# A change to a kernel

A Trainium2 kernel in raw Bass. Each change is traced through the code before it is run; then its result is given, and at the end why.

## The inputs

From the reference program:

~~~python
kernel_name = 'mk_gnn_ffn_d2_gnn_r16_6b0e25'
~~~

The reference program's inputs, by name, type and shape:

~~~text
x: float32 [1250, 768]
src: int32 [40000]
dst: int32 [40000]
L0_gnn_W1s: float32 [768, 768]
L0_gnn_b1s: float32 [768]
L0_gnn_W1d: float32 [768, 768]
L0_gnn_b1d: float32 [768]
L0_gnn_attn1: float32 [8, 96]
L0_gnn_ln1_w: float32 [768]
L0_gnn_ln1_b: float32 [768]
L0_gnn_Wos: float32 [768, 768]
L0_gnn_bos: float32 [768]
L0_gnn_Wod: float32 [768, 768]
L0_gnn_bod: float32 [768]
L0_gnn_attno: float32 [1, 768]
L0_gnn_lno_w: float32 [768]
L0_gnn_lno_b: float32 [768]
L0_ffn_phi: float32 [768, 32, 32]
L0_ffn_scale: float32 [1]
L0_ffn_w1: float32 [32, 768, 192]
L0_ffn_b1: float32 [32, 192]
L0_ffn_w2: float32 [32, 192, 768]
L0_ffn_b2: float32 [32, 768]
L1_gnn_W1: float32 [768, 768]
L1_gnn_b1: float32 [768]
L1_gnn_W2: float32 [768, 768]
L1_gnn_b2: float32 [768]
L1_ffn_router_w: float32 [768, 8]
L1_ffn_router_b: float32 [8]
L1_ffn_w1: float32 [8, 768, 1152]
L1_ffn_b1: float32 [8, 1152]
L1_ffn_w2: float32 [8, 1152, 768]
L1_ffn_b2: float32 [8, 768]
~~~

## The kernel

This version passes the check below. Parts that the changes do not touch are left out, as marked.

~~~python
from contextlib import ExitStack
import concourse.bass as bass
from concourse import mybir
ALU = mybir.AluOpType
ACT = mybir.ActivationFunctionType
AX = mybir.AxisListType
F32 = mybir.dt.float32
I32 = mybir.dt.int32
U32 = mybir.dt.uint32
FR = mybir.dt.float32r
F16, BF16 = mybir.dt.float16, mybir.dt.bfloat16
P = 128
NODES, D = 1250, 768
NB = -(-NODES // P)
ROWS = NB * P
LAST = NODES - (NB - 1) * P
KD = D // P
EDGES = 40000
WIDE = 8
WIDE_GROUPS = -(-EDGES // (P * WIDE))
WIDE_VISITS = WIDE_GROUPS + NB - 1
TILES = WIDE_GROUPS * WIDE
TQ = TILES // 4
NEAR = P // 2
NEAR_BLOCKS = -(-NODES // NEAR)
NEAR_VISITS = -(-EDGES // P) + NEAR_BLOCKS - 1
VQ = NEAR_VISITS // 4
PAIR_VISITS = -(-EDGES // (2 * P)) + NB - 1
NONE = -5.0
LENT = NB - 1
HALF = D // 2
NEG = -1.0e30
NO_NODE = 4096
HEADS = 8
BANK = 512
ds = bass.ds
def bcast(ap, axis, n):
    new = ap.unsqueeze(axis)
    shape = list(new.shape)
    shape[axis] = n
    return new.broadcast_to(shape)
class Chain:
    def __init__(self, eng, sem):
        self.eng, self.sem, self.base, self.i, self.per, self.n = eng, sem, 0, None, 0, 0
# ... lines 45 to 51 left out
    def __call__(self, ins):
        ins.then_inc(self.sem, 1)
        self.n += 1
        at = self.base + self.n
        self.eng.wait_ge(self.sem, at if self.i is None else self.i * self.per + at)
        return ins
class Scope(ExitStack):
# ... lines 59 to 66 left out
    def sb(self, name, shape, dt=F32):
        return self.enter_context(self.nc.sbuf_tensor(f"{self.name}_{name}", shape, dt))
    def ps(self, name, shape):
        return self.enter_context(self.nc.psum_tensor(f"{self.name}_{name}", shape, F32))
    def sem(self, name):
        self.sems.append(self.nc.alloc_semaphore(f"{self.name}_{name}"))
        return self.sems[-1]
def head_width(heads):
    he = D // heads + 3
    while heads * he % 4:
        he += 1
    return he
def blk(t, b):
    return t[:, ds(b, 1), :].squeeze(1)
def layer_norms(nc, dve, chain, H, X, W, weight=None, bias=None, row=None):
# ... lines 82 to 86 left out
        last = nc.vector.bn_aggr(W.mv[:, b, :], W.st[:, b])
    chain(last)
    chain(nc.vector.tensor_scalar(W.val[:], W.mv[:, :, 1:2].squeeze(2), 1e-5, None, ALU.add))
# ... lines 90 to 99 left out
        last = nc.vector.tensor_scalar(H[:, b, :], X[:, b, 0:D], W.mv[:, b, 0:1], W.rstd[:, b:b + 1], ALU.subtract, ALU.mult)
# ... lines 101 to 124 left out
def setup(nc, R, x, src, dst):
    LISTS = ((1, 6, NEAR_VISITS), (2, 7, PAIR_VISITS), (WIDE, 7, WIDE_VISITS))
    with Scope(nc, "set") as c:
# ... lines 128 to 133 left out
        steps = c.sb("steps", [P, NEAR_VISITS])
        visit_no = c.sb("visit_no", [VQ, 4])
        before = [c.sb(f"before{n}", [TQ, 4, visits], BF16) for n, (_, _, visits) in enumerate(LISTS)]
        ones, onesb = c.sb("ones", [P, P]), c.sb("onesb", [P, P], BF16)
        near_hot, pair_hot = c.sb("near_hot", [TQ, 4, NEAR_VISITS]), c.sb("pair_hot", [TQ, 4, PAIR_VISITS, 2])
# ... lines 139 to 142 left out
        blocks = c.sb("blocks", [1, NEAR_VISITS])
# ... lines 144 to 146 left out
        psN, psP, psD = c.ps("near_src", [P, BANK]), c.ps("pair_src", [P, BANK]), c.ps("pair_dst", [P, BANK])
        psL = c.ps("near_dst", [P, 4, P])
        near_u, pair_u = psU[:, 0:NEAR_VISITS], psU[:, NEAR_VISITS:NEAR_VISITS + PAIR_VISITS]
# ... lines 150 to 152 left out
        s_gi, s_id, s_iota, s_cast, s_v = (c.sem(n) for n in ("gi", "ident", "iota", "cast", "v"))
        s_before, s_units, s_hot, s_lists, s_local = (c.sem(n) for n in ("before", "units", "hot", "listed", "local"))
# ... lines 155 to 173 left out
        def _(pool):
# ... lines 175 to 177 left out
            nc.gpsimd.iota(steps[:], [[1, NEAR_VISITS]], 0, 0, **lax).then_inc(s_iota, 1)
# ... lines 179 to 182 left out
            nc.gpsimd.affine_select(out=R.ident[:], in_=ones[:], compare_op=ALU.is_equal, fill=0.0, base=0,
                                    pattern=[[-1, P]], channel_multiplier=1).then_inc(s_id, 1)
        @block.vector
        def _(dve):
# ... lines 187 to 196 left out
            firsts = rows[:, 1, :, 0:1].squeeze(2)
            for n, (tiles, bits, visits) in enumerate(LISTS):
# ... lines 199 to 225 left out
            for u, visits, to in ((near_u, NEAR_VISITS, R.near_block), (pair_u, PAIR_VISITS, R.pair_block), (wide_u, WIDE_VISITS, R.wide_block)):
# ... lines 227 to 236 left out
            nc.vector.tensor_copy(R.near_src[:], psN[:, 0:NEAR_VISITS])
            chain(nc.vector.tensor_scalar(R.valid[:], local[:], 0.0, None, ALU.is_ge))
            chain(nc.vector.scalar_tensor_tensor(out=R.valid[:], in0=local[:], scalar=float(NEAR - 1), in1=R.valid[:], op0=ALU.is_le, op1=ALU.mult))
            own = R.ends[:, 0, :, 1:P + 1]
            chain(nc.vector.scalar_tensor_tensor(out=own, in0=local[:], scalar=-NONE, in1=R.valid[:], op0=ALU.add, op1=ALU.mult))
            chain(nc.vector.tensor_scalar(own, own, NONE, None, ALU.add))
# ... lines 243 to 253 left out
        def _(pe):
            for n, (u, visits) in enumerate(((near_u, NEAR_VISITS), (pair_u, PAIR_VISITS), (wide_u, WIDE_VISITS))):
# ... lines 256 to 267 left out
            for q in range(4):
                last = nc.tensor.matmul(psN[:, 0:NEAR_VISITS], rowsf[:, 0, q, :], near_hot[:, q, :], start=(q == 0), stop=(q == 3))
# ... lines 270 to 275 left out
            for j in range(2):
                for q in range(4):
                    last = nc.tensor.transpose(turned[:, j, q, 0:TQ], rowsf[:, j, q, :], R.ident[0:TQ, 0:TQ])
            last.then_inc(s_lists, 1)
def norm_rows(nc, R, name, l2=False):
    with Scope(nc, name) as c:
# ... lines 282 to 286 left out
        def _(act):
            square_roots(nc, act, W, W.val, W.root)
            if l2:
                for b in range(NB):
                    act.wait_ge(s_row, b + 1)
                    nc.scalar.activation(sq[:, b, :], R.H[:, b, :], ACT.Square, accum_out=W.sq[:, b:b + 1]).then_inc(s_sum, 1)
# ... lines 293 to 304 left out
def project(nc, R, name, weights, table, biases, attn, heads):
    hd, he = D // heads, head_width(heads)
    width = heads * he
    with Scope(nc, name) as c:
        w = [c.sb("w0", [P, KD, D]), R.X[:, 0:KD, :]]
        bias = [c.sb(f"bias{j}", [P, D]) for j in range(2)]
        at = c.sb("attn", [P, D])
        rows = c.sb("rows", [P, D])
        rowsT = [c.sb(f"rowsT{s}", [P, KD, P]) for s in range(2)]
        out, dest = c.sb("out", [P, width]), c.sb("dest", [P, D])
        high_, low_ = (c.sb(x, [P, width], FR) for x in ("high", "low"))
# ... lines 316 to 319 left out
        s_rows, s_turn, s_turned, s_mm, s_taken, s_out, s_store = (c.sem(x) for x in ("rows", "turn", "turned", "mm", "taken", "out", "store"))
# ... lines 321 to 323 left out
        def _(sp):
            for j in range(2):
                for k in range(KD):
                    sp.dma_start(w[j][:, k, :], weights[j][k * P:(k + 1) * P, :]).then_inc(s_w[j], 16)
                if j == 0:
                    for n in range(2):
                        sp.dma_start(bias[n][:], biases[n].partition_broadcast(P)).then_inc(s_b, 16)
                    sp.dma_start(at[:], attn.partition_broadcast(P)).then_inc(s_b, 16)
                    sp.wait_ge(s_w[0], 16 * KD)
            with sp.Fori(0, NB) as b:
                sp.wait_ge(s_out, b + 1)
                sp.dma_start(table[ds(b * P, P), :], out[:]).then_inc(s_store, 16)
            sp.wait_ge(s_store, 16 * (1 + NB))
        @block.gpsimd
        def _(pool):
            for b in range(NB):
                pool.wait_ge(s_parts, b + 1)
                for h in range(2):
                    own, other = slice(h * NEAR, (h + 1) * NEAR), slice((1 - h) * NEAR, (2 - h) * NEAR)
                    nc.gpsimd.dma_start(R.fd[own, b * 2 + h, :], high_[own]).then_inc(s_moved, 16)
                    nc.gpsimd.dma_start(R.fd[other, b * 2 + h, :], low_[own]).then_inc(s_moved, 16)
# ... lines 345 to 347 left out
        def _(act):
# ... lines 349 to 352 left out
            with act.Fori(0, NB // 2) as i:
                for s in range(2):
                    b = i * 2 + s
                    act.wait_ge(s_turn, b + 1)
                    nc.scalar.copy(rows[:], blk(R.H, b)).then_inc(s_rows, 1)
                    act.wait_ge(s_turn, b + 2)
                    act.wait_ge(s_mm, b * 4 + 4)
                    nc.scalar.copy(rowsT[s][:].rearrange("p (a k) q -> p a (k q)", a=2), psT[s][:, :, 0:HALF]).then_inc(s_turned, 1)
        @block.vector
        def _(dve):
            chain = Chain(dve, s_v)
            dve.sem_inc(s_mm, 8)
            dve.sem_inc(s_taken, 4)
            def byhead(t):
                return t.rearrange("p (h e) -> p h e", h=heads)
            outs = byhead(out[:])
            nc.vector.memset(outs[:, :, hd:hd + 1], 1.0)
            if he > hd + 3:
                nc.vector.memset(outs[:, :, hd + 3:he], 0.0)
            for r in (high_, low_):
                cols = byhead(r[:].bitcast(F32))
                nc.vector.memset(cols[:, :, hd:hd + 1], 0.0)
                if he > hd + 3:
                    nc.vector.memset(cols[:, :, hd + 3:he], 0.0)
            dve.wait_ge(s_b, 48)
            def linear(low, rows, to):
                for h in range(heads):
                    last = nc.vector.scalar_tensor_tensor(out=low[:, h, 0:hd].bitcast(F32), in0=rows(h), scalar=0.2, in1=at[:, h * hd:(h + 1) * hd],
                                                          op0=ALU.mult, op1=ALU.mult, accum_out=to(h))
                return chain(last)
            with dve.Fori(0, NB) as b:
                chain.loop(b, 6)
                dve.wait_ge(s_store, b * 16 + 16)
                dve.wait_ge(s_free, b + 1)
                high, low = byhead(high_[:]), byhead(low_[:])
                hh = max(1, heads // 2)
                for a in range(2):
                    cut = slice(a * HALF, (a + 1) * HALF)
                    dve.wait_ge(s_mm, b * 4 + a + 9)
                    o = outs[:, a * hh:(a + 1) * hh, 0:hd] if heads > 1 else outs[:, :, cut]
                    p, q = (t.rearrange("p (h e) -> p h e", h=hh) for t in (psO[0][:, a, 0:HALF], bias[0][:, cut]))
                    nc.vector.tensor_tensor(o, p, q, ALU.add).then_inc(s_taken, 1)
                dve.wait_ge(s_taken, b * 4 + 6)
                linear(low, lambda h: outs[:, h, 0:hd], lambda h: outs[:, h, hd + 1:hd + 2])
                nc.vector.tensor_scalar(outs[:, :, hd + 2:hd + 3], outs[:, :, hd + 1:hd + 2], -1.0, None, ALU.mult).then_inc(s_out, 1)
                for a in range(2):
                    cut = slice(a * HALF, (a + 1) * HALF)
                    dve.wait_ge(s_mm, b * 4 + a + 11)
                    nc.vector.tensor_tensor(dest[:, cut], psO[1][:, a, 0:HALF], bias[1][:, cut], ALU.add).then_inc(s_taken, 1)
                dve.wait_ge(s_taken, b * 4 + 8)
                linear(low, lambda h: dest[:, h * hd:(h + 1) * hd], lambda h: lin[:, h, :])
                nc.vector.tensor_copy(high[:, :, hd + 1:hd + 2], lin[:])
                chain(nc.vector.tensor_copy(high[:, :, 0:hd], byhead(dest[:])))
                nc.vector.tensor_tensor(low[:, :, hd + 1:hd + 2], lin[:], high[:, :, hd + 1:hd + 2].bitcast(F32), ALU.subtract)
                chain(nc.vector.tensor_tensor(low[:, :, 0:hd], byhead(dest[:]), high[:, :, 0:hd].bitcast(F32), ALU.subtract))
                for r in (high, low):
                    chain(nc.vector.tensor_scalar(r[:, :, hd + 2:hd + 3], r[:, :, hd + 1:hd + 2].bitcast(F32), -1.0, None, ALU.mult))
                dve.sem_inc(s_parts, 1)
            chain.end(NB)
        @block.tensor
        def _(pe):
            def turn(b, s):
                pe.wait_ge(s_rows, b + 1)
                pe.wait_ge(s_turned, b + 1)
                for k in range(KD):
                    last = nc.tensor.transpose(psT[s][:, k // 3, (k % 3) * P:(k % 3 + 1) * P], rows[:, k * P:(k + 1) * P], R.ident[:])
                last.then_inc(s_turn, 1)
            def multiply(b, s):
                pe.wait_ge(s_turned, b + 3)
                for j in range(2):
                    pe.wait_ge(s_w[j], 16 * KD)
                    for a in range(2):
                        pe.wait_ge(s_taken, b * 4 + j * 2 + a + 1)
                        for k in range(KD):
                            last = nc.tensor.matmul(psO[j][:, a, 0:HALF], rowsT[s][:, k, :], w[j][:, k, a * HALF:(a + 1) * HALF],
                                                    start=(k == 0), stop=(k == KD - 1))
                        last.then_inc(s_mm, 1)
            turn(0, 0)
            with pe.Fori(0, NB // 2 - 1) as i:
                turn(i * 2 + 1, 1)
                multiply(i * 2, 0)
                turn(i * 2 + 2, 0)
                multiply(i * 2 + 1, 1)
            turn(NB - 1, 1)
            multiply(NB - 2, 0)
            multiply(NB - 1, 1)
def logits(nc, R, name, fs, attn, heads):
    hd, he = D // heads, head_width(heads)
    width = heads * he
# ... lines 442 to 449 stand in the diff
        g = R.X[:, 0:LENT, :].rearrange("p b d -> p (b d)")[:, 0:RING * width].rearrange("p (n d) -> p n d", n=RING)
        dsts, away = c.sb("dsts", [P, 2, 4 * P]), c.sb("away", [P, 2, 4 * P])
        one = c.sb("one", [P, 1])
        spread = c.sb("spread", [P, 2, 4, P], FR)
        zr = c.sb("zr", [P, 2, width])
        psZ = [c.ps(f"psZ{k}", [P, 2, BANK]) for k in range(4)]
# ... lines 456 to 462 stand in the diff
            sp.wait_ge(s_one, 1)
            sp.dma_start(at[:].rearrange("p (h e) -> p h e", h=heads)[:, :, 0:hd], attn.rearrange("(h e) -> h e", h=heads).partition_broadcast(P)).then_inc(s_at, 16)
            def load(t, s):
                sp.wait_ge(s_away, t + 1)
                sp.dma_start(dsts[:, s, :], R.near_rows.rearrange("(t k) p -> t (k p)", k=4)[ds(t, 1), :].squeeze(0).partition_broadcast(P)).then_inc(s_d[s], 16)
            with sp.Fori(0, PAIRS) as i:
                for s in range(2):
                    load(i * 2 + s, s)
            load(BATCHES - 1, 0)
        @block.scalar
        def _(act):
            act.sem_inc(s_away, 2)
# ... lines 475 to 480 stand in the diff
                nc.scalar.activation(away[:, s], dsts[:, s, :], ACT.Abs, bias=R.minus_near[:]).then_inc(s_away, 1)
                act.wait_ge(s_mm, t * 4 + 4)
                act.wait_ge(s_away, t + 3)
                nc.scalar.activation(spread[:, s].rearrange("p k e -> p (k e)"), away[:, s], ACT.Relu, scale=-1.0, bias=one[:]).then_inc(s_spread, 1)
            spreads(0, 0, 0)
# ... lines 486 to 503 stand in the diff
            dve.wait_ge(s_at, 16)
            ah = at[:].rearrange("p (h e) -> p h e", h=heads)
# ... lines 506 to 552 stand in the diff
        S = c.sb("S", [VQ, 4, heads, W])
        pen = c.sb("pen", [VQ, 2, 4, heads, W])
        run = c.sb("run", [VQ, 2, heads, W])
        sides = c.sb("sides", [VQ, 4, 4, heads])
        rowsd = c.sb("rowsd", [heads, 4, NEAR_VISITS])
        a = c.sb("a", [heads, 6, NEAR_VISITS])
        seen = c.sb("seen", [heads, 2, NEAR_VISITS])
        carry = c.sb("carry", [heads, 2, NEAR_VISITS])
        psS = c.ps("psS", [P, 2, 4, P])
        psR = c.ps("psR", [heads, 4, BANK])
        psC = c.ps("psC", [P, BANK])
        s_v, s_turn, s_copied, s_side, s_rows, s_carry, s_back = (c.sem(x) for x in ("v", "turn", "copied", "side", "rows", "carry", "back"))
        s_exp, s_exped, s_ret, s_retd = c.sem("exp"), c.sem("exped"), c.sem("ret"), c.sem("retd")
        s_masked = c.sem("masked")
        block = c.enter_context(nc.Block())
        @block.tensor
        def _(pe):
            for q in range(4):
                for h in range(heads):
                    n = q * heads + h
                    if n >= 8 and n % 4 == 0:
                        pe.wait_ge(s_copied, n // 4 - 1)
                    t = nc.tensor.transpose(psS[0:VQ, n // 4 % 2, n % 4, :], R.L[:, h, q * VQ:(q + 1) * VQ], R.ident[:])
                    if n % 4 == 3:
                        t.then_inc(s_turn, 1)
            pe.wait_ge(s_side, 1)
            for j in range(4):
                for q in range(4):
                    last = nc.tensor.transpose(psR[:, j, q * VQ:(q + 1) * VQ], sides[:, q, j, :], R.ident[0:VQ, 0:VQ])
            last.then_inc(s_rows, 1)
            pe.wait_ge(s_carry, 1)
            for j in range(2):
                for q in range(4):
                    last = nc.tensor.transpose(psC[0:VQ, (j * 4 + q) * heads:(j * 4 + q + 1) * heads], carry[:, j, q * VQ:(q + 1) * VQ], R.ident[0:heads, 0:heads])
            last.then_inc(s_back, 1)
            for h in range(heads):
                if h == 0:
                    pe.wait_ge(s_masked, 4)
                if h >= 2:
                    pe.wait_ge(s_retd, h - 1)
                back = psS[:, h % 2, :, :].rearrange("p a b -> p (a b)")
                for q in range(4):
                    lo, hi = (0, 2 * PAIR_VISITS) if q == 0 else (max(0, q * VQ - NEAR_BLOCKS), min(2 * PAIR_VISITS, q * VQ + VQ + 2 * NB))
                    last = nc.tensor.matmul(back[:, lo:hi], S[:, q, h, 1:P + 1], R.turn[:, q, lo:hi], start=(q == 0), stop=(q == 3), skip_group_check=True)
                last.then_inc(s_ret, 1)
        @block.scalar
        def _(act):
            for n in range(heads):
                act.wait_ge(s_turn, n + 1)
                for k in range(4):
                    m = n * 4 + k
                    last = nc.scalar.copy(S[:, m // heads, m % heads, 1:P + 1], psS[0:VQ, n % 2, k, :])
                last.then_inc(s_copied, 1)
            for q in range(4):
                act.wait_ge(s_exp, q + 1)
                nc.scalar.activation(S[:, q, :, 1:P + 1], S[:, q, :, 1:P + 1], ACT.Exp).then_inc(s_exped, 1)
            for h in range(heads):
                act.wait_ge(s_ret, h + 1)
                nc.scalar.copy(R.L[:, h, :], psS[:, h % 2, :, :].rearrange("p a b -> p (a b)")[:, 0:NEAR_VISITS]).then_inc(s_retd, 1)
        @block.gpsimd
        def _(pool):
            for q in range(4):
                pool.wait_ge(s_exped, q + 1)
                w = S[:, q, :, 1:P + 1]
                nc.gpsimd.tensor_tensor(w, w, bcast(R.valid[:, q, :], 1, heads), ALU.mult).then_inc(s_masked, 1)
        @block.vector
        def _(dve):
            chain = Chain(dve, s_v)
            flat = "p h w -> p (h w)"
            def scans():
                for q in range(4):
                    yield q
                    chain(nc.vector.tensor_tensor_scan(run[:, 0].rearrange(flat), pen[:, 0, q].rearrange(flat), S[:, q].rearrange(flat), NEG, ALU.add, ALU.max))
                    chain(nc.vector.tensor_tensor_scan(run[:, 1].rearrange(flat)[:, ::-1], pen[:, 1, q].rearrange(flat)[:, ::-1], S[:, q].rearrange(flat)[:, ::-1], NEG, ALU.add, ALU.max))
                    yield q
            chain(nc.vector.memset(pen[:], 0.0))
            for q in range(4):
                same = run[:, 0, 0, 0:P - 1]
                e = R.ends[:, 0, q]
                chain(nc.vector.tensor_tensor(same, e[:, 2:P + 1], e[:, 1:P], ALU.not_equal))
# ... lines 633 to 644 left out
            for q in it:
                next(it)
                nc.vector.tensor_copy(sides[:, q, 0, :], run[:, 0, :, P:P + 1].squeeze(2))
                chain(nc.vector.tensor_copy(sides[:, q, 1, :], run[:, 1, :, 1:2].squeeze(2)))
            dve.sem_inc(s_side, 1)
            dve.wait_ge(s_rows, 1)
            chain(nc.vector.tensor_copy(rowsd[:], psR[:, :, 0:NEAR_VISITS]))
            last, first, dfirst, dlast = (rowsd[:, j, :] for j in range(4))
            whole, cont, nocont = a[:, 0, :], a[:, 1, :], a[:, 2, :]
            T1 = NEAR_VISITS - 1
            nc.vector.tensor_tensor(whole, dfirst, dlast, ALU.is_equal)
            nc.vector.tensor_tensor(cont[:, 0:T1], dfirst[:, 1:NEAR_VISITS], dlast[:, 0:T1], ALU.is_equal)
            chain(nc.vector.memset(cont[:, T1:NEAR_VISITS], 0.0))
            chain(nc.vector.tensor_scalar(nocont[:, 0:T1], cont[:, 0:T1], -NEG, NEG, ALU.mult, ALU.add))
            nc.vector.tensor_tensor(a[:, 3, 1:NEAR_VISITS], whole[:, 1:NEAR_VISITS], cont[:, 0:T1], ALU.mult)
            nc.vector.tensor_tensor(a[:, 4, 0:NEAR_VISITS], whole, cont, ALU.mult)
# ... lines 661 to 665 left out
            chain(nc.vector.memset(carry[:, 1, T1:NEAR_VISITS], NEG))
            nc.vector.tensor_tensor(carry[:, 0, 1:NEAR_VISITS], seen[:, 0, 0:T1], a[:, 2, 0:T1], ALU.add)
            chain(nc.vector.tensor_tensor(carry[:, 1, 0:T1], seen[:, 1, 1:NEAR_VISITS], a[:, 2, 0:T1], ALU.add))
# ... lines 669 to 679 left out
def aggregate(nc, R, name, table, width, heads=0, count=False, x=None):
    cols = width + bool(count)
    cuts = [(0, width // 2), (width // 2, cols)]
    he = width // heads
    SPLIT = heads == 1
    RING, DEEP = 8, 4
    LOOPS = PAIR_VISITS // DEEP
    TAIL = PAIR_VISITS - LOOPS * DEEP
    with Scope(nc, name) as c:
        g = c.sb("g", [P, RING, cols])
# ... lines 690 to 693 left out
        s_g = [c.sem(f"g{j}") for j in range(RING)]
        s_w = [c.sem(f"w{k}") for k in range(2)]
        s_mm, s_high, s_sel, s_add = c.sem("mm"), c.sem("high"), c.sem("sel"), c.sem("add")
# ... lines 697 to 704 left out
        def _(pool):
            pool.wait_ge(s_zero, 1)
            for n in range(2 * PAIR_VISITS):
                if n >= RING:
                    pool.wait_ge(s_mm, n - RING + 1 + 8)
                nc.gpsimd.indirect_dma_start(
                    out=g[:, n % RING, 0:width], out_offset=None, in_=table,
                    in_offset=bass.IndirectOffsetOnAxis(ap=R.pair_src[:, n:n + 1], axis=0)).then_inc(s_g[n % RING], 16)
        @block.vector
        def _(dve):
            chain = Chain(dve, s_v)
            if count:
                chain(nc.vector.memset(g[:, :, width:cols], 1.0))
# ... lines 718 to 721 left out
            def make(v, j, i):
                dve.wait_ge(s_mm, v * 2 + 2)
                nc.vector.tensor_tensor(sel[:, j], bcast(R.nodes[:, 0:P], 1, 2), bcast(R.pair_dst[:, ds(v * 2, 2)], 2, P), ALU.is_equal).then_inc(s_sel, 1)
                if SPLIT:
                    dve.wait_ge(s_high, v + 1)
                    nc.vector.scalar_tensor_tensor(out=low[:, j % 2, :], in0=g[:, j * 2, :], scalar=R.L[:, 0, ds(v * 2, 1)],
                                                   in1=high[:, j % 2, :].bitcast(F32), op0=ALU.mult, op1=ALU.subtract).then_inc(s_w[0], 1)
                else:
                    rows = g[:, j * 2, 0:width].rearrange("p (h e) -> p h e", h=heads)
                    dve.wait_ge(s_g[j * 2], i * 16 + 16)
                    nc.vector.tensor_tensor(rows, rows, R.L[:, :, ds(v * 2, 1)].broadcast_to([P, heads, he]), ALU.mult).then_inc(s_w[0], 1)
            def add(v, j):
                b = dve.value_load(R.pair_block[0:1, ds(v, 1)], min_val=0, max_val=NB - 1)
                dve.wait_ge(s_add, v * 2 + 8)
                dve.wait_ge(s_mm, v * 2 + 10)
                for a, (lo, hi) in enumerate(cuts):
                    acc = R.acc[:, ds(b, 1), lo:hi].squeeze(1)
                    nc.vector.tensor_tensor(acc, acc, psO[j][:, a, 0:hi - lo], ALU.add).then_inc(s_add, 1)
# ... lines 740 to 750 left out
        def _(act):
            def weigh(v, j, i):
                if SPLIT:
                    act.wait_ge(s_g[j * 2], i * 16 + 16)
                    act.wait_ge(s_mm, v * 2 + 5)
                    nc.scalar.activation(high[:, j % 2, :], g[:, j * 2, :], ACT.Copy, scale=R.L[:, 0, ds(v * 2, 1)]).then_inc(s_high, 1)
                act.wait_ge(s_g[j * 2 + 1], i * 16 + 16)
                for h in range(heads):
                    rows = g[:, j * 2 + 1, h * he:(h + 1) * he]
                    last = nc.scalar.activation(rows, rows, ACT.Copy, scale=R.L[:, h, ds(v * 2 + 1, 1)])
# ... lines 761 to 767 left out
        def _(pe):
            def visit(v, j):
                pe.wait_ge(s_add, v * 2 + 2)
                pe.wait_ge(s_sel, v + 1)
                for k in range(2):
                    pe.wait_ge(s_w[k], v + 1)
                    for a, (lo, hi) in enumerate(cuts):
                        if SPLIT and k == 0:
                            for t, rows in enumerate((high, low)):
                                last = nc.tensor.matmul(psO[j][:, a, 0:hi - lo], sel[:, j, k, :], rows[:, j % 2, lo:hi], start=(t == 0), stop=False)
                        else:
                            last = nc.tensor.matmul(psO[j][:, a, 0:hi - lo], sel[:, j, k, :].bitcast(F32), g[:, j * 2 + k, lo:hi], start=(k == 0), stop=(k == 1))
                    last.then_inc(s_mm, 1)
            with pe.Fori(0, LOOPS) as i:
                for j in range(DEEP):
                    visit(i * DEEP + j, j)
            for j in range(TAIL):
                visit(LOOPS * DEEP + j, j)
def finish_gat(nc, R, name, heads, weight, bias, first):
    hd, he = D // heads, head_width(heads)
    with Scope(nc, name) as c:
# ... lines 789 to 807 left out
        def _(dve):
            chain = Chain(dve, s_v)
            if first:
                chain(nc.vector.tensor_scalar(W.val[:], R.acc[:, :, heads * he:heads * he + 1].squeeze(2), 1.0, None, ALU.add))
            acc = R.acc[:, :, 0:heads * he].rearrange("p b (h e) -> p b h e", h=heads)
# ... lines 813 to 838 left out
def soft_logits(nc, R, name, phi, scale, disp, comb, ph):
    with Scope(nc, name) as c:
# ... lines 841 to 850 left out
        s_rows, s_turn, s_turned, s_mm, s_scaled, s_exp, s_sub = (c.sem(x) for x in ("rows", "turn", "turned", "mm", "scaled", "exp", "sub"))
# ... lines 852 to 858 left out
        def _(dve):
# ... lines 860 to 875 left out
            with dve.Fori(0, NB // 2) as i:
                chain.loop(i, 14)
                for s in range(2):
# ... lines 879 to 885 left out
                    chain(nc.vector.tensor_reduce(rm[:, s:s + 1], gm[:, s].squeeze(2), AX.X, ALU.max))
# ... lines 887 to 897 left out
        def _(act):
# ... lines 899 to 905 left out
            def turn(b, s):
                act.wait_ge(s_turn, b + 1)
                nc.scalar.copy(rows[s][:], blk(R.H, b)).then_inc(s_rows, 1)
                act.wait_ge(s_turn, b + 3)
                act.wait_ge(s_mm, b + 1)
                nc.scalar.copy(rowsT[s][:].rearrange("p (a k) q -> p a (k q)", a=2), psT[s][:, :, 0:HALF]).then_inc(s_turned, 1)
            def exponentials(b, s):
                act.wait_ge(s_sub, b + 1)
                nc.scalar.activation(blk(comb, b), sq[:, s, :], ACT.Exp, bias=rm[:, s:s + 1], accum_out=rs[:, s:s + 1]).then_inc(s_exp, 1)
# ... lines 915 to 926 left out
        def _(pe):
# ... lines 928 to 933 left out
            def turn(b, s):
                pe.wait_ge(s_rows, b + 1)
                for k in range(KD):
                    last = nc.tensor.transpose(psT[s][:, k // 3, (k % 3) * P:(k % 3 + 1) * P], rows[s][:, k * P:(k + 1) * P], R.ident[:])
# ... lines 938 to 954 left out
def soft_slots(nc, R, name, disp, slotsT):
    with Scope(nc, name) as c:
        ps = [c.ps(f"ps{j}", [P, BANK]) for j in range(4)]
        s_mm, s_copy = c.sem("mm"), c.sem("copy")
# ... lines 959 to 970 left out
        def _(act):
            for n in range(2 * KD):
                act.wait_ge(s_mm, n + 1)
                nc.scalar.copy(slotsT[:, n // 2, n % 2 * BANK:(n % 2 + 1) * BANK], ps[n % 4][:]).then_inc(s_copy, 1)
def soft_experts(nc, R, name, w1, b1, w2, b2, slotsT, eo):
    with Scope(nc, name) as c:
# ... lines 977 to 989 left out
        def _(sp):
            sp.dma_start(b1r[:], b1).then_inc(s_b, 16)
            def load(g, s):
                sp.wait_ge(s_free[s], g + 1)
                for j in range(2):
                    e = g * 4 + 2 * s + j
                    sp.dma_start(w1t[s][:, j], w1[ds(e, 1)].squeeze(0).rearrange("(k p) h -> p k h", p=P)).then_inc(s_w1[s], 16)
                    sp.dma_start(w2t[s][:, j], w2[ds(e, 1)].squeeze(0).rearrange("(m p) d -> p m d", p=HC)).then_inc(s_w2[s], 16)
# ... lines 998 to 1004 left out
        def _(act):
# ... lines 1006 to 1008 left out
            nc.scalar.copy(b1t[:], psB[:]).then_inc(s_bc, 1)
            act.wait_ge(s_bc, 1)
            with act.Fori(0, G) as g:
                for j in range(4):
# ... lines 1013 to 1015 left out
                    for m in range(2):
                        last = nc.scalar.activation(hT[:, j, m, :], psH[j % 2][:, m, :], ACT.Gelu, bias=b1t[:, m, ds(g * 4 + j, 1)])
# ... lines 1018 to 1032 left out
        def _(pe):
            pe.wait_ge(s_b, 80)
            for m in range(2):
                last = nc.tensor.transpose(psB[:, m, :], b1r[:, m * HC:(m + 1) * HC], R.ident[0:EXPERTS, 0:EXPERTS])
            last.then_inc(s_bt, 1)
            with pe.Fori(0, G // 2) as i:
                for t in range(2):
                    g = i * 2 + t
                    def hidden(j):
                        if j % 2 == 0:
                            pe.wait_ge(s_w1[j // 2], g * 32 + 32)
                        for m in range(2):
                            for k in range(KD):
                                last = nc.tensor.matmul(psH[j % 2][:, m, :], w1t[j // 2][:, j % 2, k, m * HC:(m + 1) * HC],
                                                        slotsT[:, k, ds(g * P + j * SLOTS, SLOTS)], start=(k == 0), stop=(k == KD - 1))
# ... lines 1048 to 1070 left out
def soft_combine(nc, R, name, comb, eo):
    with Scope(nc, name) as c:
# ... lines 1073 to 1076 left out
        s_rows, s_turn, s_turned, s_mm, s_add = (c.sem(x) for x in ("rows", "turn", "turned", "mm", "add"))
        block = c.enter_context(nc.Block())
        @block.scalar
        def _(act):
            act.sem_inc(s_turn, 2)
            act.sem_inc(s_mm, 2)
            with act.Fori(0, NB // 2) as i:
                for s in range(2):
                    b = i * 2 + s
                    act.wait_ge(s_turn, b + 1)
                    nc.scalar.copy(rows[s][:], blk(comb, b)).then_inc(s_rows, 1)
                    act.wait_ge(s_turn, b + 3)
                    act.wait_ge(s_mm, b + 1)
                    nc.scalar.copy(rowsT[s][:].rearrange("p (a k) q -> p a (k q)", a=2), psT[s][:]).then_inc(s_turned, 1)
# ... lines 1091 to 1100 left out
        def _(pe):
            def turn(b, s):
                pe.wait_ge(s_rows, b + 1)
                for k in range(KS):
                    last = nc.tensor.transpose(psT[s][:, k // 4, (k % 4) * P:(k % 4 + 1) * P], rows[s][:, k * P:(k + 1) * P], R.ident[:])
# ... lines 1106 to 1122 left out
def edge_counts(nc, R, name):
    BY_ACT = 2
    PAIRS = WIDE_VISITS // 2
    with Scope(nc, name) as c:
# ... lines 1127 to 1129 left out
        away = c.sb("away", [P, 2, BY_ACT, ROWS], F16)
# ... lines 1131 to 1133 left out
        s_v, s_zero, s_cast, s_sel, s_pick, s_mm, s_add = (c.sem(x) for x in ("v", "zero", "cast", "sel", "pick", "mm", "add"))
        s_minus, s_away = c.sem("minus"), c.sem("away")
        block = c.enter_context(nc.Block())
        def visits(eng, one):
            with eng.Fori(0, PAIRS) as i:
                for s in range(2):
                    one(i, s)
            if WIDE_VISITS % 2:
                one(PAIRS, 0)
# ... lines 1143 to 1146 left out
        def _(act):
# ... lines 1148 to 1150 left out
            def make(i, s):
                v = i * 2 + s
                grp = act.value_load(R.wide_group[0:1, ds(v, 1)], min_val=0, max_val=WIDE_GROUPS - 1)
                act.wait_ge(s_mm, v + 1)
                for n in range(BY_ACT):
                    k = WIDE - BY_ACT + n
                    nc.scalar.activation(away[:, s, n, :], nodes[:], ACT.Abs, bias=minus[:, ds(grp * WIDE + k, 1)]).then_inc(s_away, 1)
                for n in range(BY_ACT):
                    act.wait_ge(s_away, v * BY_ACT + n + 1)
                    last = nc.scalar.activation(pick[:, s, WIDE - BY_ACT + n, :], away[:, s, n, :], ACT.Relu, scale=-1.0, bias=one[:])
# ... lines 1161 to 1163 left out
        def _(dve):
# ... lines 1165 to 1171 left out
            def make(i, s):
                v = i * 2 + s
                grp = dve.value_load(R.wide_group[0:1, ds(v, 1)], min_val=0, max_val=WIDE_GROUPS - 1)
                blk_ = dve.value_load(R.wide_block[0:1, ds(v, 1)], min_val=0, max_val=NB - 1)
                dve.wait_ge(s_mm, v + 1)
                nc.vector.tensor_tensor(sel[:, s], bcast(R.nodes[:, ds(blk_ * P, P)], 1, WIDE), bcast(R.dst[:, ds(grp * WIDE, WIDE)], 2, P), ALU.is_equal)
                for k in range(WIDE - BY_ACT):
                    last = nc.vector.tensor_scalar(pick[:, s, k, :], nodes[:], srcf[:, ds(grp * WIDE + k, 1)], None, ALU.is_equal)
                last.then_inc(s_sel, 1)
            def add(i, s):
                v = i * 2 + s
                blk_ = dve.value_load(R.wide_block[0:1, ds(v, 1)], min_val=0, max_val=NB - 1)
                dve.wait_ge(s_mm, v + 3)
                dve.wait_ge(s_add, v + 2)
                cols = R.CT[:, :, ds(blk_ * P, P)]
# ... lines 1187 to 1201 left out
            for b in range(NB):
                own = R.CT[:, b, b * P:(b + 1) * P]
                nc.vector.tensor_tensor(own, own, R.ident[:], ALU.add)
# ... lines 1205 to 1217 left out
def gcn_layer(nc, R, name, rows, weight, bias, first):
    CH = 2 * P
    with Scope(nc, name) as c:
# ... lines 1221 to 1225 left out
        s_w, s_b, s_rows, s_mix, s_copied, s_mm, s_taken, s_y = (c.sem(x) for x in ("weights", "bias", "rows", "mix", "copied", "mm", "taken", "y"))
# ... lines 1227 to 1232 left out
        def _(act):
            def copy(c_, s):
                act.wait_ge(s_mm, c_ * 4 + 4)
                for a in range(KD // 2):
                    act.wait_ge(s_mix, c_ * 3 + a + 1)
                    nc.scalar.copy(sumT[s][:, 2 * a:2 * a + 2, :].rearrange("p k i -> p (k i)"), psY[s][:, a, :]).then_inc(s_copied, 1)
            copy(0, 0)
            with act.Fori(0, NB // 4) as i:
                copy(i * 2 + 1, 1)
                copy(i * 2 + 2, 0)
        @block.vector
        def _(dve):
# ... lines 1245 to 1251 left out
            with dve.Fori(0, NB) as b:
                for a in range(2):
                    cut = slice(a * HALF, (a + 1) * HALF)
                    dve.wait_ge(s_mm, b * 2 + a + 9)
                    nc.vector.scalar_tensor_tensor(out=y[:, a, :], in0=psO[:, a, 0:HALF], scalar=R.dinv[:, ds(b, 1)], in1=bs[:, cut],
                                                   op0=ALU.mult, op1=ALU.add).then_inc(s_taken, 1)
                    dve.wait_ge(s_taken, b * 2 + a + 3)
                    if first:
                        nc.vector.tensor_scalar(R.out[:, ds(b, 1), cut].squeeze(1), y[:, a, :], 0.0, R.dinv[:, ds(b, 1)], ALU.max, ALU.mult).then_inc(s_y, 1)
                    else:
                        xb = R.X[:, ds(b, 1), cut].squeeze(1)
# ... lines 1263 to 1265 left out
        def _(pe):
            def mix(c_, s, start=False):
                pe.wait_ge(s_copied, c_ * 3 + 3)
                for k in range(KD):
                    for b in range(NB):
                        if start and k == 0:
                            pe.wait_ge(s_rows, b + 1)
                        last = nc.tensor.matmul(psY[s][:, k // 2, (k % 2) * CH:(k % 2 + 1) * CH], rows[:, b, k * P:(k + 1) * P],
                                                R.CT[:, b, ds(c_ * CH, CH)], start=(b == 0), stop=(b == NB - 1))
# ... lines 1275 to 1294 left out
MB = (TOP * NODES - ME) // P + ME
# ... lines 1296 to 1298 left out
def route(nc, R, name, wr, br, rows_table, slot_table):
    with Scope(nc, name) as c:
# ... lines 1301 to 1304 left out
        which, whichf = c.sb("which", [P, NB, ME], U32), c.sb("whichf", [P, NB, TOP])
# ... lines 1306 to 1320 left out
        s_w, s_v, s_c, s_rows, s_turn, s_turned, s_mm = (c.sem(x) for x in ("weights", "v", "consts", "rows", "turn", "turned", "mm"))
# ... lines 1322 to 1336 left out
        def _(pool):
# ... lines 1338 to 1349 left out
            for b in range(NB):
                for k in range(TOP):
                    nc.gpsimd.indirect_dma_start(out=slot_table, out_offset=bass.IndirectOffsetOnAxis(ap=R.slot[:, b, k:k + 1], axis=0),
                                                 in_=nodei[:, b:b + 1], in_offset=None).then_inc(s_sc, 16)
        @block.scalar
        def _(act):
            act.sem_inc(s_turn, 2)
            with act.Fori(0, NB // 2) as i:
                for s in range(2):
                    b = i * 2 + s
                    act.wait_ge(s_turn, b + 1)
                    nc.scalar.copy(rows[s][:], blk(R.H, b)).then_inc(s_rows, 1)
# ... lines 1362 to 1364 left out
        def _(dve):
# ... lines 1366 to 1427 left out
            sf = slotf[:].squeeze(3)
# ... lines 1429 to 1441 left out
        def _(pe):
            pe.wait_ge(s_w, 32)
            pe.wait_ge(s_v, 1)
            def turn(b, s):
                pe.wait_ge(s_rows, b + 1)
                for k in range(KD):
                    last = nc.tensor.transpose(psT[s][:, k // 3, (k % 3) * P:(k % 3 + 1) * P], rows[s][:, k * P:(k + 1) * P], R.ident[:])
# ... lines 1449 to 1468 left out
def experts(nc, R, name, rows_table, w1, b1, w2, b2, out_table):
    with Scope(nc, name) as c:
# ... lines 1471 to 1484 left out
        PAIRS = MB // 2
        assert MB % 2
        def blocks(eng, one, last=None):
            with eng.Fori(0, PAIRS) as i:
                for s in range(2):
                    one(i, s)
            (last or one)(PAIRS, 0)
        @block.sync
        def _(sp):
            sp.dma_start(b1r[:], b1).then_inc(s_b, 16)
            def load(i, s, first=False):
                j = i * 2 + s
                e = sp.value_load(R.block_expert[0:1, ds(j, 1)], min_val=0, max_val=ME - 1)
                fresh = sp.value_load(R.block_fresh[0:1, ds(j, 1)], min_val=0, max_val=1)
                sp.wait_ge(s_h, j * KH + KH)
                sp.dma_start(w1t[s][:], w1[ds(e, 1)].squeeze(0).rearrange("(k p) h -> p k h", p=P), cond=fresh, cond_hint=True).then_inc(s_w1[s], 16)
# ... lines 1501 to 1503 left out
                sp.dma_start(w2t[s][:], w2[ds(e, 1)].squeeze(0).rearrange("(k p) d -> p k d", p=P), cond=fresh, cond_hint=True).then_inc(s_w2[s], 16)
                sp.dma_start(b2t[s], b2[ds(e, 1)].squeeze(0).partition_broadcast(P)).then_inc(s_b2[s], 16)
            def store(i, s):
                sp.wait_ge(s_add, i * 2 + s + 3)
                sp.dma_start(out_table[ds((i * 2 + s) * P, P), :], y[s]).then_inc(s_st[s], 16)
# ... lines 1509 to 1511 left out
            with sp.Fori(0, PAIRS - 1) as i:
# ... lines 1513 to 1515 left out
            store(PAIRS - 1, 0)
            load(PAIRS, 0)
            store(PAIRS - 1, 1)
            store(PAIRS, 0)
            for s in range(2):
                sp.wait_ge(s_st[s], 16 * (1 + PAIRS + (1 - s)))
        @block.gpsimd
        def _(pool):
            def gather(i, s):
                pool.wait_ge(s_turn, i * 2 + s + 1)
                nc.gpsimd.tensor_copy(R.list[:, s:s + 1], R.slot_node[:, ds(i * 2 + s, 1)]).then_inc(s_bc, 1)
                pool.wait_ge(s_bc, i * 2 + s + 1)
                pool.nop(nofuse=True)
                nc.gpsimd.indirect_dma_start(out=rows[s], out_offset=None, in_=rows_table,
                                             in_offset=bass.IndirectOffsetOnAxis(ap=R.list[:, s:s + 1], axis=0)).then_inc(s_rows[s], 16)
            blocks(pool, gather)
        @block.scalar
        def _(act):
            act.wait_ge(s_bt, 1)
            nc.scalar.copy(b1t[:], psY[:, 0, 0:KH * ME].rearrange("p (k e) -> p k e", e=ME)).then_inc(s_b, 1)
            act.wait_ge(s_b, 17)
            def gelus(i, s):
                j = i * 2 + s
                e = act.value_load(R.block_expert[0:1, ds(j, 1)], min_val=0, max_val=ME - 1)
                act.wait_ge(s_y, j + 1)
                for m in range(KH):
                    act.wait_ge(s_h, (j + 2) * KH + m + 1)
                    nc.scalar.activation(hT[s][:, m, :], psH[m % 4][:, 0:P], ACT.Gelu, bias=b1t[:, m, ds(e, 1)]).then_inc(s_gelu, 1)
# ... lines 1544 to 1567 left out
        def _(pe):
            pe.wait_ge(s_b, 16)
            for k in range(KH):
                last = nc.tensor.transpose(psY[:, 0, k * ME:(k + 1) * ME], b1r[:, k * P:(k + 1) * P], R.ident[0:ME, 0:ME])
            last.then_inc(s_bt, 1)
            pe.wait_ge(s_b, 17)
            def turn(j, s):
                pe.wait_ge(s_rows[s], (j - s) * 8 + 16)
                for k in range(KD):
                    last = nc.tensor.transpose(psT[:, k // 3, (k % 3) * P:(k % 3 + 1) * P], rows[s][:, k * P:(k + 1) * P], R.ident[:])
# ... lines 1578 to 1600 left out
def combine(nc, R, name, out_table, out):
    with Scope(nc, name) as c:
        g = [[R.H[:, 2 * s + k, :] for k in range(TOP)] for s in range(4)]
        s_v, s_done, s_st = c.sem("v"), c.sem("done"), c.sem("st")
        s_g = [c.sem(f"g{s}") for s in range(4)]
        block = c.enter_context(nc.Block())
        @block.gpsimd
        def _(pool):
            for b in range(NB):
# ... lines 1610 to 1612 left out
                for k in range(TOP):
                    nc.gpsimd.indirect_dma_start(out=g[b % 4][k][0:m], out_offset=None, in_=out_table,
                                                 in_offset=bass.IndirectOffsetOnAxis(ap=R.slot[0:m, b, k:k + 1], axis=0)).then_inc(s_g[b % 4], 16)
        @block.vector
        def _(dve):
            chain = Chain(dve, s_v)
            for b in range(NB):
                dve.wait_ge(s_g[b % 4], 32 * (b // 4 + 1))
# ... lines 1621 to 1631 left out
def program(nc, A, out):
    with ExitStack() as ctx:
        def sb(name, shape, dt=F32):
            return ctx.enter_context(nc.sbuf_tensor(name, shape, dt))
        class R:
            pass
        R.ident = sb("ident", [P, P])
        R.nodes = sb("nodes", [P, ROWS])
        R.X = sb("X", [P, NB, D])
        R.H = sb("H", [P, NB, D])
        R.src = sb("src", [P, TILES], I32)
        R.dst = sb("dst", [P, TILES])
        R.wide_group, R.wide_block = sb("wide_group", [1, WIDE_VISITS], I32), sb("wide_block", [1, WIDE_VISITS], I32)
        R.dinv = sb("dinv", [P, NB])
        R.near_rows = nc.dram_tensor("near_rows", (NEAR_VISITS, P), F32, kind="Internal").ap()
        def table(name, width, rows=ROWS):
            return nc.dram_tensor(name, (rows, width), F32, kind="Internal").ap()
        with ExitStack() as gat:
            def keep(name, shape, dt=F32):
                return gat.enter_context(nc.sbuf_tensor(name, shape, dt))
            R.ends, R.valid = keep("ends", [VQ, 1, 4, P + 2]), keep("valid", [VQ, 4, P])
            R.near_src, R.pair_src = keep("near_src", [P, NEAR_VISITS], I32), keep("pair_src", [P, 2 * PAIR_VISITS], I32)
            R.pair_dst = keep("pair_dst", [P, 2 * PAIR_VISITS])
            R.near_block, R.pair_block = keep("near_block", [1, NEAR_VISITS], I32), keep("pair_block", [1, PAIR_VISITS], I32)
# ... lines 1656 to 1659 left out
            R.L = gat.enter_context(nc.sbuf_tensor("L", [P, HEADS, NEAR_VISITS], F32))
            layers = ((1, HEADS, "W1s", "W1d", "b1s", "b1d", "attn1", "ln1_w", "ln1_b"),
                      (2, 1, "Wos", "Wod", "bos", "bod", "attno", "lno_w", "lno_b"))
            for n, heads, ws, wd, bs, bd, at, lw, lb in layers:
                ws, wd, bs, bd, at, lw, lb = (A["L0_gnn_" + x] for x in (ws, wd, bs, bd, at, lw, lb))
                at = at.rearrange("h d -> (h d)")
                width = heads * head_width(heads)
                fs = table(f"fs{n}", width)
                with nc.sbuf_tensor(f"fd{n}", [P, NEAR_BLOCKS, width], FR) as R.fd:
                    project(nc, R, f"p{n}", [ws, wd], fs, [bs, bd], at, heads)
                    logits(nc, R, f"l{n}", fs, at, heads)
                edge_softmax(nc, R, f"s{n}", heads)
                with nc.sbuf_tensor(f"acc{n}", [P, NB, width + (n == 1)], F32) as R.acc:
                    aggregate(nc, R, f"a{n}", fs, width, heads, count=(n == 1), x=A["x"] if n == 2 else None)
                    finish_gat(nc, R, f"f{n}", heads, lw, lb, n == 1)
        norm_rows(nc, R, "ln1", l2=True)
        with ExitStack() as soft:
            comb = soft.enter_context(nc.sbuf_tensor("comb", [P, NB, SE], F32))
            slotsT = soft.enter_context(nc.sbuf_tensor("slotsT", [P, KD, SE], F32))
            with nc.sbuf_tensor("disp", [P, NB, SE], F32) as disp:
# ... lines 1680 to 1685 left out
        with ExitStack() as gcn:
            R.CT = gcn.enter_context(nc.sbuf_tensor("CT", [P, NB, ROWS], F32))
# ... lines 1688 to 1692 left out
        R.gate, R.slot = sb("gate", [P, NB, TOP]), sb("slot", [P, NB, TOP], I32)
        R.slot_node, R.block_expert = sb("slot_node", [P, MB], I32), sb("block_expert", [1, MB], I32)
        R.block_fresh = sb("block_fresh", [1, MB], I32)
        R.list = sb("list", [P, 2], I32)
# ... lines 1697 to 1720 left out
~~~

## The check

Each version is built for the chip and then run in the instruction-level simulator with its race detector on. The run must end, and the outputs must be finite and agree with the reference within bounds. A version can fail by a data race, a semaphore race, a deadlock, NaN or inf, wrong values, a read of memory that it has not written, or a refusal by the build. The simulator fills memory that was never written with NaN and refuses most reads of bytes that still belong to an earlier tile.

## Change 1, to the kernel above

~~~diff
--- before.py
+++ after.py
@@ -442,8 +442,6 @@
     half = width // 2
     RING = 8
     cuts = [(0, half), (half, width)]
-    by_pe = half + (3 * he if heads > 1 else half // 2)
-    added = [(0, half), (half, by_pe)]
     PAIRS, BATCHES = VQ // 2, VQ
     with Scope(nc, name) as c:
         at = c.sb("attn", [P, width])
@@ -456,7 +454,7 @@
         s_at, s_v, s_one, s_z = c.sem("attn"), c.sem("v"), c.sem("one"), c.sem("z")
         s_g = [c.sem(f"g{k}") for k in range(RING)]
         s_d = [c.sem(f"d{s}") for s in range(2)]
-        s_away, s_spread, s_mm, s_part = (c.sem(x) for x in ("away", "spread", "mm", "part"))
+        s_away, s_spread, s_spreaded, s_mm, s_part = (c.sem(x) for x in ("away", "spread", "spreaded", "mm", "part"))
         block = c.enter_context(nc.Block())
         @block.sync
         def _(sp):
@@ -475,6 +473,10 @@
             act.sem_inc(s_mm, 8)
             act.sem_inc(s_spread, 2)
             act.wait_ge(s_one, 1)
+            def take(n, j):
+                act.wait_ge(s_spreaded, n + 1)
+                act.wait_ge(s_part, n + 1)
+                nc.scalar.copy(g[:, j, :].rearrange("p (a e) -> p a e", a=2), psZ[j % 4][:, :, 0:half]).then_inc(s_mm, 1)
             def spreads(t, s, i):
                 act.wait_ge(s_d[s], i * 16 + 16)
                 act.wait_ge(s_spread, t + 1)
@@ -486,18 +488,21 @@
             with act.Fori(0, PAIRS) as i:
                 for s in range(2):
                     spreads(i * 2 + s + 1, 1 - s, i + s)
+                    for k in range(4):
+                        take(i * 8 + s * 4 + k, s * 4 + k)
+            for k in range(4):
+                take(BATCHES * 4 - 4 + k, k)
         @block.gpsimd
         def _(pool):
             for n in range(NEAR_VISITS):
-                if n >= RING:
-                    pool.wait_ge(s_part, n - RING + 1 + 4)
+                pool.wait_ge(s_mm, n + 9)
                 nc.gpsimd.indirect_dma_start(
                     out=g[:, n % RING, :], out_offset=None, in_=fs,
-                    in_offset=bass.IndirectOffsetOnAxis(ap=R.near_src[:, n:n + 1], axis=0)).then_inc(s_g[n % RING], 16)
+                    in_offset=bass.IndirectOffsetOnAxis(ap=R.near_src[:, n:n + 1], axis=0), compute_op=ALU.add).then_inc(s_g[n % RING], 16)
         @block.vector
         def _(dve):
             chain = Chain(dve, s_v)
-            dve.sem_inc(s_part, 4)
+            dve.sem_inc(s_part, RING)
             chain(nc.vector.memset(one[:], 1.0))
             chain(nc.vector.memset(at[:], 0.0))
             dve.sem_inc(s_one, 1)
@@ -506,47 +511,36 @@
             nc.vector.memset(ah[:, :, hd + 1:hd + 2], 1.0)
             nc.vector.memset(ah[:, :, hd + 2:hd + 3], -1.0)
             chain(nc.vector.tensor_scalar(ah[:, :, 0:hd], ah[:, :, 0:hd], 0.8, None, ALU.mult))
-            def reduce(n, j):
-                k = j % 4
-                dve.wait_ge(s_mm, n + 9)
-                own = psZ[k][:, 1, by_pe - half:half]
-                nc.vector.tensor_tensor(own, own, g[:, j, by_pe:width], ALU.add).then_inc(s_z, 1)
-                if heads == 1:
-                    dve.wait_ge(s_z, n + 1)
-                    last = nc.vector.scalar_tensor_tensor(out=zr[:, k % 2, :].rearrange("p (a e) -> p a e", a=2), in0=psZ[k][:, :, 0:half], scalar=0.0,
-                                                          in1=at[:].rearrange("p (a e) -> p a e", a=2), op0=ALU.max, op1=ALU.mult, accum_out=R.L[:, 0, ds(n, 1)])
-                for h in range(heads if heads > 1 else 0):
-                    lo, hi = h * he, (h + 1) * he
-                    if lo == by_pe:
-                        dve.wait_ge(s_z, n + 1)
-                    last = nc.vector.scalar_tensor_tensor(out=zr[:, k % 2, lo:hi], in0=psZ[k][:, lo // half, lo % half:lo % half + he], scalar=0.0, in1=at[:, lo:hi],
+            def reduce(n, j, i):
+                dve.wait_ge(s_g[j], i * 16 + 16)
+                dve.wait_ge(s_part, n + RING - 1)
+                for h in range(heads):
+                    cut = slice(h * he, (h + 1) * he)
+                    last = nc.vector.scalar_tensor_tensor(out=zr[:, j % 2, cut], in0=g[:, j, cut], scalar=0.0, in1=at[:, cut],
                                                           op0=ALU.max, op1=ALU.mult, accum_out=R.L[:, h, ds(n, 1)])
                 last.then_inc(s_part, 1)
             with dve.Fori(0, PAIRS) as i:
                 for j in range(8):
-                    reduce(i * 8 + j, j)
+                    reduce(i * 8 + j, j, i)
             for j in range(4):
-                reduce(BATCHES * 4 - 4 + j, j)
-            dve.wait_ge(s_part, NEAR_VISITS + 4)
+                reduce(BATCHES * 4 - 4 + j, j, PAIRS)
+            dve.wait_ge(s_part, NEAR_VISITS + RING)
         @block.tensor
         def _(pe):
-            def visit(n, j, i, t):
+            def visit(n, j, t):
                 k = j % 4
                 b = pe.value_load(R.near_block[0:1, ds(n, 1)], min_val=0, max_val=NEAR_BLOCKS - 1)
                 if k == 0:
                     pe.wait_ge(s_spread, t + 3)
-                pe.wait_ge(s_part, n + 1)
+                pe.wait_ge(s_mm, n + 5)
                 for a, (lo, hi) in enumerate(cuts):
-                    nc.tensor.matmul(psZ[k][:, a, 0:half], spread[:, j // 4, k, :], R.fd[:, ds(b, 1), lo:hi].squeeze(1), start=True, stop=True)
-                pe.wait_ge(s_g[j], i * 16 + 16)
-                for a, (lo, hi) in enumerate(added):
-                    last = nc.tensor.matmul(psZ[k][:, a, 0:hi - lo], R.ident[:], g[:, j, lo:hi], start=False, stop=True, skip_group_check=True)
-                last.then_inc(s_mm, 1)
+                    last = nc.tensor.matmul(psZ[k][:, a, 0:half], spread[:, j // 4, k, :], R.fd[:, ds(b, 1), lo:hi].squeeze(1), start=True, stop=True)
+                last.then_inc(s_spreaded, 1)
             with pe.Fori(0, PAIRS) as i:
                 for j in range(8):
-                    visit(i * 8 + j, j, i, i * 2 + j // 4)
+                    visit(i * 8 + j, j, i * 2 + j // 4)
             for j in range(4):
-                visit(BATCHES * 4 - 4 + j, j, PAIRS, BATCHES - 1)
+                visit(BATCHES * 4 - 4 + j, j, BATCHES - 1)
 def edge_softmax(nc, R, name, heads):
     W = P + 2
     with Scope(nc, name) as c:
~~~

### Trace

1. The hunks in order.
- Hunk 1 drops `by_pe` and `added`; `cuts` stays.
- Hunk 2 adds semaphore `s_spreaded`; `s_z` stays allocated and loses its user.
- Hunk 3 adds ACT's `take`: it copies `psZ[j % 4]` (two banks) into `g[:, j, :]` and increments `s_mm`.
- Hunk 4 calls `take` four times after each `spreads`, and four times at the end. Pool now waits `s_mm >= n + 9` for every gather, and the gather gets `compute_op=ALU.add`. DVE's seed of `s_part` goes from 4 to RING = 8.
- Hunk 5 makes `reduce` read `g` instead of `psZ`, waiting on `s_g[j]` and `s_part`. PE's `visit` does only the spread matmuls, waits `s_mm >= n + 5`, and increments `s_spreaded`.

2. Sizes. `NEAR_VISITS` = 313 + 20 - 1 = 332, so VQ = 83, PAIRS = 41 and BATCHES = 83. The loops cover n = 0..327 and the tails 328..331. With heads = 8, he = 99, width = 792, half = 396. With heads = 1, he rises from 771 to 772, width = 772, half = 386. Both halves fit a 512-column bank. `g` needs 8 * 792 = 6336 floats of the 9 * 768 = 6912 in the lent part of `R.X`, so there is no overrun and no new buffer.

3. Legality of `take`. Source `psZ[j % 4][:, :, 0:half]` is [P, 2, half] fp32 in PSUM; destination `g[:, j, :]` viewed as "p (a e) -> p a e" has the same shape in SBUF. ScalarE reads PSUM and writes SBUF. Two halves cover all of width, so every byte of slot j is written before the accumulating gather reads it. What `R.X` held before is therefore irrelevant.

4. Does the accumulating gather have a legal queue and operands? It is issued by `nc.gpsimd`, and the Trainium skill's DMA page ties accumulation during DMA to SWDGE, which is that queue. Source table and `g` are both fp32, so there is no cast. A row is 792 elements, below the 2048 the page gives for CCE. The page's warning about repeated destination indices concerns a scatter; here the offsets select source rows (`in_offset`), and each destination partition is named once. Whether this builder takes `compute_op` on the gather form is not shown in the printed lines; the page does speak of indirect accumulating DMAs.

5. The same page warns that nothing holds an accumulate's destination between its read and its write. Can anything else touch slot j then? Before gather n, ACT's `take(n)` writes it; Pool waits `s_mm >= n + 9`, and with the seed of 8 that is takes 0..n complete. After gather n, `reduce(n)` waits `s_g[j] >= i * 16 + 16`, the full count for trip i. `take(n + 8)` waits `s_part >= n + 9`, which is 8 + (n + 1), hence `reduce(n)` complete. Writer, adder, reader and next writer form a chain through completion increments, and only one DMA is ever outstanding per `s_g[j]`. For n = 8, j = 0: take 8 needs `s_part >= 9`, reduce 0 done; gather 8 needs `s_mm >= 17`; reduce 8 needs `s_g[0] >= 32`. No overlap.

6. PSUM reuse. Visit n writes `psZ[n % 4]` after `s_mm >= n + 5`, which is 8 + (n - 3): takes 0..n-4 complete. Visit 4 needs 9, take 0 done. `take(n)` waits `s_spreaded >= n + 1`; that is incremented on the second matmul, and MATMULs complete in program order, so both banks are filled. Four tiles times two banks are separate; PE and ACT never meet in one bank. DVE no longer touches PSUM here.

7. `spread` reuse. `spreads(t)` waits `s_mm >= t * 4 + 4`, now meaning takes through 4t - 5 complete, the last visit of batch t - 2. Those takes waited for the matmuls that read `spread[:, s]`. For t = 2: 12, takes 0..3. PE waits `s_spread >= t + 3` at the head of batch t: seed 2 plus t + 1 Relus. The meaning of `s_mm` changed, but the slot is still free when overwritten.

8. Can ACT block itself? ACT now waits on its own `s_mm`. In trip i, half s, `spreads` has t = 2i + s + 1 and needs 8i + 4s + 8, i.e. takes 0..8i+4s-1, all issued earlier on ACT. First trips:
- `spreads(0)` needs `s_mm >= 4`, seed 8; `s_spread` becomes 3.
- `spreads(1)` needs 8, met by the seed.
- Visits 0..3 need 5..8, met; takes 0..3 need `s_spreaded` 1..4 and `s_part` 1..4, met by seed 8; `s_mm` becomes 12.
- `spreads(2)` needs 12, met; visits 4..7 need 9..12; takes 4..7 need `s_part` 5..8.
- `spreads(3)` needs 16, met; take 8 needs `s_part >= 9`, from reduce 0, which needs gather 0, which needs take 0.
Each wait points at a smaller n, and `spreads(t + 1)` precedes takes of batch t, so PE always has its spread. There is no cycle.

9. The distance rows. `load(t, s)` waits `s_away >= t + 1`, seed 2, satisfied by Abs t - 2; this code is untouched. `spreads(82, 0, 41)` needs `s_d[0] >= 672` = 42 loads, and the even t from 0 to 82 are 42.

10. DVE. `reduce(n)` waits `s_part >= n + 7`: reduces 0..n-2 complete, freeing `zr[:, j % 2]`. For n = 0 and 1 the waits are 7 and 8, met by the seed. `at` is read after chained writes and the wait on `s_at`. Columns of `zr` differ per head, and each `accum_out` has its own `R.L` element. Removed waits were on `s_mm` and `s_z`, which guarded PSUM that DVE no longer touches.

11. Last trips. Tail takes 328..331 raise `s_mm` to 340, and Pool's n = 331 asks 340. Tail `reduce(328 + j, j, 41)` asks `s_g[j] >= 672`: gathers 0..331 give slots 0..3 42 each. The last DVE wait asks 332 + 8 = 340, reached. Semaphore sources: `s_mm` is incremented by ACT alone, `s_part` by DVE alone, `s_spreaded` by PE alone, and the seeds of `s_mm` and `s_part` are issued ahead of that engine's compute increments, so here no two unordered increments can meet one wait.

12. Values. Before, PSUM held fd plus g (the last columns added on DVE), then max with 0, times `at`, summed per head. After, `g` = fd copied, plus the gathered row in fp32, then the same expression with the same cuts. The start=True matmul overwrites; the removed start=False ident matmuls had added the row, and the DMA adds it once. The result agrees to rounding.

13. Weighing. The riskiest new access is the read-modify-write of `g[:, n % RING, :]` by the gather; `pool.wait_ge(s_mm, n + 9)` before it and `act.wait_ge(s_part, n + 1)` before the next overwrite close it. Remaining doubt lies with the builder's acceptance of an accumulating gather. The forecast is a pass.

Verdict before the run: it passes the check (chance of passing: 85 in 100).

### Result

The version passed the check. It also gave the right result on a Trainium2 chip.

## Why change 1 passed

A near version failed with a data race:

~~~text
RaceCondition: Single-core race (core 0)
WRITE(l1_zr) without proper synchronization with prior op WRITE(l1_zr) which is DVE instruction #412, but this WRITE is only synchronized with DVE instructions through #411.
Prior Instruction I-2379 : DVE TensorScalarPtr out=[dt.float32@l1_zr_set:[[1584, 128], [1, 99]], dt.float32@L_set:R[DVE_tmp_2377][[2656, 128], [1, 1]]] in=[dt.float32@X_set:[[7680, 128], [1, 99]], 0, dt.float32@l1_attn_set:[[792, 128], [1, 99]]] op0=AluOpType.max reverse0=False op1=AluOpType.mult reverse1=False apply_transpose=False is_tensor_scalar_addr=False is_scalar_tensor_tensor=True is_tensor_tensor_scan=False negate_second_output=False 
[cut]
~~~

From that version to this one:

~~~diff
--- before.py
+++ after.py
@@ -514,4 +514,5 @@
             def reduce(n, j, i):
                 dve.wait_ge(s_g[j], i * 16 + 16)
+                dve.wait_ge(s_part, n + RING - 1)
                 for h in range(heads):
                     cut = slice(h * he, (h + 1) * he)
~~~

The easiest place to break is the reuse of `zr`. `reduce` writes `zr[:, j % 2, cut]`, so reduce n overwrites the slot of reduce n - 2 on the same engine. With a seed of 8, `dve.wait_ge(s_part, n + RING - 1)` asks for n + 7 = 8 + (n - 1), so reduces 0..n-2 are complete.

The near version lacks exactly that line, and its run reports two writes of `l1_zr` with the prior write, DVE #412, uncovered. The remaining `s_g[j]` wait reaches back only to reduce n - 8: gather n needs take n, which needs `s_part >= n + 1`. For n = 2 that covers no reduce. The second write is cut from the message; likely the pair is head 0 of reduces 0 and 2, with #411 the last instruction before the loop.

In the kernel before the change, `dve.wait_ge(s_z, n + 1)` likely gave this order: the add it waits on was issued after the previous reduce.

The deciding rule comes from the message: program order on DVE does not order two writes. The Trainium skill measures only a same-engine read after a write. Nothing printed reads `zr` back; the near version on a chip is not run.

The accumulating gather is closed by `pool.wait_ge(s_mm, n + 9)` and `act.wait_ge(s_part, n + 1)`.

The trace in hindsight. The forecast was right. Step 10 decides the `zr` question with the correct count; step 5 closes the accumulate.

Step 8 is false in "Each wait points at a smaller n": take n waits for visit n, gather n for take n, and reduce n for gather n, at the same n. There is still no cycle, because these are successive stages and the remaining waits point back.

Step 10 is false by omission in "which guarded PSUM that DVE no longer touches": the removed `s_z` wait likely also ordered `zr`, a duty the new `s_part` wait takes over.

Step 4 left open whether the builder takes `compute_op` on this gather; the build settles that, and the chip run confirmed the result. The other counts hold on recounting.

To carry over. When a change removes waits from a loop that rotates a scratch buffer, count which earlier write to the same slot the remaining waits cover, even when both writes are on VectorE and nothing reads the scratch.
